# A change to a kernel

A Trainium2 kernel in Tile. Each change is traced through the code before it is run; then its result is given, and at the end why.

## The inputs

From the reference program:

~~~python
kernel_name = 'mk_adaln_d1_jaxref_r4_48d38d'
~~~

The reference program's inputs, by name, type and shape:

~~~text
L0_attn_x: float32 [4, 1024, 256]
L0_attn_w_qkv: float32 [768, 256]
L0_attn_b_qkv: float32 [768]
L0_attn_w_o: float32 [256, 256]
L0_attn_b_o: float32 [256]
L0_ffn_gate_weight: float32 [32, 256]
L0_ffn_e_score_correction_bias: float32 [32]
L0_ffn_experts_gate_up: float32 [32, 256, 256]
L0_ffn_experts_down: float32 [32, 256, 128]
L0_ffn_shared_gate_w: float32 [256, 256]
L0_ffn_shared_up_w: float32 [256, 256]
L0_ffn_shared_down_w: float32 [256, 256]
L0_c: float32 [4, 256]
L0_wmod: float32 [256, 1536]
~~~

## The kernel

This version passes the check below. Parts that the changes do not touch are left out, as marked.

~~~python
from contextlib import ExitStack
import concourse.bass as bass
import concourse.tile as tile
from concourse import mybir
from concourse.masks import make_identity
from concourse._compat import with_exitstack
F32 = mybir.dt.float32
I32 = mybir.dt.int32
AF = mybir.ActivationFunctionType
ALU = mybir.AluOpType
AX = mybir.AxisListType
P = 128
B, S, D = 4, 1024, 256
H, HD = 16, 16
NG = H // 4
VD = HD + 1
VW = H * VD + 15
VW += VW % 2
NT = B * S // P
TB = S // P
KK = D // P
E, I, TOP_K, N_GROUP, TOPK_GROUP = 32, 128, 6, 8, 4
GS = E // N_GROUP
GROUPS = ((0, 1, 2), (3,))
ROUTE_SCALE = 2.5
EPS = 1e-5
ROWS = [len(bs) * S * TOP_K for bs in GROUPS]
SURE = -(-(ROWS[0] - E * (P - 1)) // P) // 4 * 4
MOST = ROWS[0] // P
TAIL = sum(ROWS) // P
SUM = TAIL + E
XW = D + 16
ASIDE = (SUM + 1) * P
LOWEST = -3.0e38
TAKEN = 3.0e38
# ... lines 36 to 57 left out
):
    nc = tc.nc
    const = ctx.enter_context(tc.tile_pool(name="const", bufs=1))
    psum = ExitStack()
    ps1 = psum.enter_context(tc.tile_pool(name="ps1", bufs=7, space=bass.MemoryType.PSUM))
    ps2 = psum.enter_context(tc.tile_pool(name="ps2", bufs=1, space=bass.MemoryType.PSUM))
    def bank(name):
        return ps1.tile([P, 512], F32, tag="bank", name=name)
    x_sb = const.tile([P, NT, D], F32, name="x_sb")
    x_v = x.rearrange("(t p) d -> p t d", p=P)
    out_v = out.rearrange("(t p) d -> p t d", p=P)
    nc.sync.dma_start(out=x_sb[:, 0:TB, :], in_=x_v[:, 0:TB, :])
    ident = const.tile([P, P], F32, name="ident")
    make_identity(nc, ident)
    nhalf = const.tile([P, TB], F32, name="nhalf")
    nc.gpsimd.memset(nhalf, -0.5)
    sa = const.tile([P, KK, B], F32, name="sa")
    ca1 = const.tile([P, KK, B], F32, name="ca1")
    dram = ctx.enter_context(tc.tile_pool(name="dram", bufs=2, space=bass.MemoryType.DRAM))
    mod_rows = dram.tile([B, 4, D], F32, name="mod_rows", bufs=1)
    def run(*steps):
        steps = list(steps)
        while steps:
            for s in list(steps):
                if next(s, s) is s:
                    steps.remove(s)
    def chain(*parts):
        for p in parts:
            yield from p
    lnp = ctx.enter_context(tc.tile_pool(name="lnp", bufs=2))
    fr1 = ctx.enter_context(tc.tile_pool(name="fr1", bufs=1))
    fr2 = ctx.enter_context(tc.tile_pool(name="fr2", bufs=2))
    fr3 = ctx.enter_context(tc.tile_pool(name="fr3", bufs=3))
    fr4 = ctx.enter_context(tc.tile_pool(name="fr4", bufs=B))
    proj = ExitStack()
    prp = proj.enter_context(tc.tile_pool(name="prp", bufs=1, side="right"))
    wq_sb = prp.tile([P, KK, D], F32, name="wq_sb")
    wk_sb = prp.tile([P, KK, D], F32, name="wk_sb")
    wv_sb = prp.tile([P, KK, VW], F32, name="wv_sb")
    bq_sb = prp.tile([P, KK], F32, name="bq_sb")
    bk_sb = prp.tile([P, KK], F32, name="bk_sb")
    bv_sb = prp.tile([P, VW], F32, name="bv_sb")
    attn = ExitStack()
    ap3 = attn.enter_context(tc.tile_pool(name="ap3", bufs=3))
    wp = attn.enter_context(tc.tile_pool(name="wp", bufs=1))
    vp = attn.enter_context(tc.tile_pool(name="vp", bufs=2))
    with tc.tile_pool(name="setup", bufs=1) as sp:
        cT_sb = sp.tile([P, KK, B], F32, name="cT_sb")
        wmod_sb = sp.tile([P, KK, 6 * D], F32, name="wmod_sb")
# ... lines 107 to 113 left out
        for b in range(1, B):
            nc.sync.dma_start(
                out=x_sb[:, b * TB : (b + 1) * TB, :], in_=x_v[:, b * TB : (b + 1) * TB, :]
            )
        sc = sp.tile([P, KK, B], F32, name="sc")
# ... lines 119 to 135 left out
        rows = sp.tile([B, 4, D], F32, name="rows")
# ... lines 137 to 148 left out
        for part in (0, 3):
            row = rows[:, part, :]
            sgn = sp.tile([B, D], F32, name=f"sgn_{part}", tag="sgn")
            nc.vector.tensor_scalar(sgn, row, 0.0, 2.0, ALU.is_ge, ALU.mult)
            neg = sp.tile([B, D], F32, name=f"neg_{part}", tag="neg")
            nc.vector.tensor_scalar(neg, row, -1.0, 0.25, ALU.mult, ALU.max)
            nc.vector.tensor_max(row, row, neg)
            nc.vector.scalar_tensor_tensor(row, sgn, -1.0, row, ALU.add, ALU.mult)
        nc.sync.dma_start(out=mod_rows[:, :, :], in_=rows)
    def statistics_steps(t0, n, name, res):
        st = lnp.tile([P, TB, 6], F32, name=f"st_{name}_{t0}", tag="st")
        mv = lnp.tile([P, TB, 2], F32, name=f"mv_{name}_{t0}", tag="mv")
# ... lines 161 to 165 left out
        ve = lnp.tile([P, TB], F32, name=f"ve_{name}_{t0}", tag="ve")
        rstd = lnp.tile([P, TB], F32, name=f"rstd_{name}_{t0}", tag="rstd")
# ... lines 168 to 170 left out
    def layernorm_T(b, scale1, shift, dst):
# ... lines 172 to 175 left out
        for half in range(2):
            xn = fr2.tile([P, 4, D], F32, name=f"xn_{b}_{half}", tag="turn")
# ... lines 178 to 196 left out
    gate_sb = fr1.tile([P, KK, E], F32, name="gate_sb")
    eb_sb = fr1.tile([P, E], F32, name="eb_sb")
    nc.scalar.dma_start(out=gate_sb, in_=gateT)
    nc.scalar.dma_start(out=eb_sb, in_=ebias.partition_broadcast(P))
    ones = fr1.tile([P, P], F32, name="ones")
    nc.gpsimd.memset(ones, 1.0)
    before = fr1.tile([P, P], F32, name="before")
    nc.gpsimd.affine_select(
        before, ones, pattern=[[1, P]], compare_op=ALU.is_gt, fill=0.0, base=0,
        channel_multiplier=-1,
    )
    upto = fr1.tile([P, P], F32, name="upto")
# ... lines 209 to 212 left out
    going = fr1.tile([P, E * TB], F32, name="going")
    nc.gpsimd.memset(going, 1.0)
    nc.gpsimd.memset(going.rearrange("p (e t) -> p e t", t=TB)[:, :, 0:1], 0.0)
    thresholds = fr1.tile([E, NT], F32, name="thresholds")
    own = fr1.tile([P, SUM], F32, name="own")
    tails = fr1.tile([P, E], F32, name="tails")
    slots = fr1.tile([P, TOP_K], F32, name="slots")
    sources = fr1.tile([P, NT], F32, name="sources")
# ... lines 221 to 233 left out
    xd = dram.tile([SUM * P, XW], F32, name="xd", bufs=1)
    yd = dram.tile([ASIDE + sum(ROWS), D], F32, name="yd", bufs=1)
    paces, copies = [], []
    def after(instruction, names):
        for name in names:
            tc.add_manual_dep(
                instruction.ins, name,
                mybir.DependencyInfo(mybir.DependencyClass.Sync, mybir.DependencyReason.DATA),
                reason="order",
            )
    def clear_steps():
        zero = prp.tile([P, XW], F32, name="zero")
        nc.gpsimd.memset(zero, 0.0)
        rows = xd[SURE * P :, :].rearrange("(n r p) d -> n p r d", p=P, r=8)
        for i in range((SUM - SURE) // 8):
            clear = nc.scalar.dma_start(
                out=rows[i], in_=zero.unsqueeze(1).to_broadcast([P, 8, XW])
            )
            after(clear, paces[-1:])
            yield
    h2s, h2ds, chosens, combs, ranks, carries, counts, bases, placed = ({} for _ in range(9))
    places, weights, numbers, scatters, backs = ({} for _ in range(5))
    def temp(b, slot, a, c):
        t = fr1.tile([P, TB * (E + 8)], F32, name=f"temp_{b}_{slot}", tag=f"temp{slot}")
        return t[:, : a * c].rearrange("p (a c) -> p a c", c=c)
    def small(name, *shape, dtype=F32):
        return fr1.tile(list(shape), dtype, name=name, tag=name.split("_", 1)[0])
    def front_steps(b):
        mods = small(f"mods_{b}", P, 2, D)
        nc.sync.dma_start(out=mods, in_=mod_rows[b, 1:3, :].partition_broadcast(P))
        res = []
        h2d = h2ds[b] = dram.tile([S, D], F32, name=f"h2d_{b}", bufs=1)
        logits = temp(b, 0, TB, E)
        eng = nc.gpsimd if b + 1 < B else nc.vector
        for half in range(2):
# ... lines 269 to 278 left out
            if b == B - 1 and half == 0:
                rows = fr2.tile([P, 4, XW], F32, name=f"rows_{b}", tag="turn")
            else:
                if b not in h2s:
                    h2s[b] = fr2.tile([P, TB, XW], F32, name=f"h2_{b}", tag="h2")
                if b == B - 1:
                    nc.sync.dma_start(
                        out=h2s[b][:, :4, :D],
                        in_=h2d[: 4 * P, :].rearrange("(t p) d -> p t d", p=P),
                    )
                rows = h2s[b][:, t0 : t0 + 4, :]
            for t in range(4):
                h = rows[:, t, :D]
                x_t = x_sb[:, b * TB + t0 + t, :]
                if b == B - 1:
                    nc.scalar.activation(
                        h, x_t, AF.Identity, scale=rstd[:, t : t + 1], bias=shift[:, t : t + 1]
                    )
                else:
# ... lines 298 to 303 left out
            for _ in range(2):
                yield
            nc.sync.dma_start(out=tokens, in_=rows[:, :, :D])
            h2T = fr2.tile([P, KK, 512], F32, name=f"h2T_{b}_{half}", tag="turn")
            for kk in range(KK):
# ... lines 309 to 315 left out
            for i in range(0, 4, 2):
# ... lines 317 to 328 left out
                yield
        score = temp(b, 1, TB, E)
        nc.scalar.activation(score, logits, AF.Sigmoid)
        yield
        sfc = temp(b, 2, TB, E)
        nc.vector.tensor_add(sfc, score, eb_sb.unsqueeze(1).to_broadcast([P, TB, E]))
        gsc = small(f"gsc_{b}", P, TB, N_GROUP + 4)
# ... lines 336 to 352 left out
        nc.vector.tensor_scalar(gmask, grep[:, :, :N_GROUP], TAKEN, None, ALU.is_ge)
        msc = temp(b, 3, TB, E + 8)
        nc.gpsimd.memset(msc, LOWEST)
        mm = temp(b, 0, TB, E)
        nc.vector.tensor_mul(
            mm.rearrange("p t (g s) -> p t g s", s=GS),
# ... lines 359 to 368 left out
        nc.vector.memset(m8[:, :, TOP_K:], LOWEST)
        mrep = temp(b, 2, TB, E + 8)
        for t in range(TB):
            nc.vector.match_replace(mrep[:, t, :], m8[:, t, :], msc[:, t, :], TAKEN)
            if t % 4 == 3:
                yield
        chosen = chosens[b] = fr3.tile([P, E, TB], F32, name=f"chosen_{b}", tag="chosen")
        chosen_t = chosen.rearrange("p e t -> p t e")
        nc.vector.tensor_scalar(chosen_t, mrep[:, :, :E], TAKEN, None, ALU.is_ge)
        comb = combs[b] = fr3.tile([P, TB, E], F32, name=f"comb_{b}", tag="comb")
# ... lines 379 to 387 left out
        yield
        flat = chosen.rearrange("p e t -> p (e t)")
        sums = temp(b, 1, E, TB)
        nc.vector.tensor_tensor_scan(
            sums.rearrange("p e t -> p (e t)"), going, flat, 0.0, ALU.mult, ALU.add
        )
        earlier = temp(b, 2, 1, E * TB)[:, 0, :]
        nc.vector.tensor_sub(earlier, sums.rearrange("p e t -> p (e t)"), flat)
        yield
        pr = bank(f"pr_{b}")
        nc.tensor.matmul(pr[:, : E * TB], ones, earlier, start=True, stop=False)
        nc.tensor.matmul(pr[:, : E * TB], before, flat, start=False, stop=True)
        first = b == 0
        rank = ranks[b] = fr3.tile([P, E, TB], F32, name=f"rank_{b}", tag="rank")
# ... lines 402 to 414 left out
        carry = carries[b] = fr3.tile([P, E], F32, name=f"carry_{b}", tag="carry")
        count = counts[b] = fr3.tile([E, 1], F32, name=f"count_{b}", tag="count")
# ... lines 417 to 423 left out
    def count_blocks(gi, rows, n):
        above = small(f"above_{gi}", E, NT)[:, :n]
        nc.vector.tensor_scalar(above, thresholds[:, :n], rows, None, ALU.is_lt)
        need = fr1.tile([E, P], F32, name="need") if gi == 0 else temp(B, 2, 1, P)[:E, 0, :]
        nc.vector.tensor_reduce(need[:, 0:1], above, AX.X, ALU.add)
        nc.vector.tensor_scalar(need, ones[:E, :], need[:, 0:1], None, ALU.mult)
        return need
    needs, ends, bounds, deltas = [], [], [], []
    def base_steps(gi):
        rows = small(f"rows_{gi}", E, 2)
# ... lines 434 to 438 left out
        need = count_blocks(gi, rows[:, 0:1], (NT - TB, TB)[gi])
        needs.append(need)
        yield
        pb = bank(f"pb_{gi}")
        parts = [(need, before, upto)] + [(n, ones, ones) for n in needs[:gi]]
        for i, (n, to_all, to_own) in enumerate(parts):
            first, last = i == 0, i == len(parts) - 1
            nc.tensor.matmul(pb[:, :E], n, to_all[:E, :E], start=first, stop=last)
        for i, (n, to_all, to_own) in enumerate(parts):
            first, last = i == 0, i == len(parts) - 1
            nc.tensor.matmul(
                pb[:E, E : E + 1], to_own[:E, :E], n[:, 0:1], start=first, stop=last
# ... lines 451 to 453 left out
        base, bound, delta = (
            fr1.tile([P, E], F32, name=f"{name}_{gi}") for name in ("base", "bound", "delta")
# ... lines 456 to 462 left out
        else:
# ... lines 464 to 466 left out
            nc.vector.tensor_sub(delta, delta, tails)
        bounds.append(bound)
        deltas.append(delta)
        end = fr1.tile([E, 1], F32, name=f"end_{gi}")
        nc.vector.tensor_scalar(end, pb[:E, E : E + 1], float(P), None, ALU.mult)
        ends.append(end)
        yield
        s0, s1 = ((0, SURE), (SURE, TAIL))[gi]
        pe = bank(f"pe_{gi}")
        for i, end in enumerate(ends):
            past = temp(B + gi, i, 1, s1 - s0)[:E, 0, :]
            nc.vector.tensor_scalar(past, own[:E, s0:s1], end, None, ALU.is_ge)
            nc.tensor.matmul(
# ... lines 480 to 482 left out
        number = numbers[gi] = fr1.tile([1, s1 - s0], I32, name=f"number_{gi}")
        whose = pe[0:1, : s1 - s0]
        if gi == 1:
            again, whose = (temp(B, i, 1, s1 - s0)[0:1, 0, :] for i in (2, 3))
            nc.vector.tensor_scalar(again, pe[0:1, : s1 - s0], float(E), float(E), ALU.is_ge, ALU.mult)
            nc.vector.tensor_sub(whose, pe[0:1, : s1 - s0], again)
        nc.vector.tensor_scalar(number, whose, float(E - 1), float(2 * I), ALU.min, ALU.mult)
        yield
    def place_step(gi, b):
        place, far = temp(b, 1, E, TB), temp(b, 3, E, TB)
        for_all = [t.unsqueeze(2).to_broadcast([P, E, TB]) for t in (bounds[gi], deltas[gi], bases[gi])]
        nc.vector.tensor_tensor(far, ranks[b], for_all[0], ALU.is_ge)
        nc.vector.tensor_mul(far, far, for_all[1])
        nc.vector.tensor_add(place, ranks[b], for_all[2])
        nc.vector.tensor_add(place, place, far)
        nc.vector.tensor_mul(place, place, chosens[b])
        return place
    def place_steps(gi, bs):
        for b in bs:
            place = place_step(gi, b)
            p8 = placed[b] = fr4.tile([P, TB, 8], F32, name=f"p8_{b}", tag="p8")
            yield
            for t in range(TB):
                nc.vector.max(p8[:, t, :], place[:, :, t])
                if t % 4 == 3:
                    yield
            pi = places[b] = fr4.tile([P, TB, 8], I32, name=f"pi_{b}", tag="pi")
            nc.vector.tensor_scalar(pi, p8, -1.0, 0.0, ALU.add, ALU.max)
    def weight_steps(gi, b):
        place = place_step(gi, b)
        wk = weights[b] = fr4.tile([P, TB, 8], F32, name=f"wk_{b}", tag="wk")
        yield
        for k in range(TOP_K):
            is_k = temp(b, 2, TB, E)
            nc.vector.tensor_tensor(
                is_k, place.rearrange("p e t -> p t e"),
                placed[b][:, :, k : k + 1].to_broadcast([P, TB, E]), ALU.is_equal,
            )
            nc.vector.tensor_mul(is_k, is_k, combs[b])
            nc.vector.tensor_reduce(wk[:, :, k], is_k, AX.X, ALU.add)
            yield
    def scatter_steps(gi):
        scatters[gi] = []
        order = GROUPS[gi][1:] + GROUPS[gi][:1]
        for n, b in enumerate(order):
# ... lines 528 to 532 left out
            for t in range(TB):
                if t == 4 and n == 1:
                    c = order[2]
                    h2s[c] = fr2.tile([P, TB, XW], F32, name=f"h2_again_{c}", tag="h2")
# ... lines 537 to 539 left out
                for k in range(TOP_K):
                    i = nc.gpsimd.indirect_dma_start(
                        out=xd[:, :],
                        out_offset=bass.IndirectOffsetOnAxis(
                            ap=places[b][:, t, k : k + 1], axis=0
                        ),
                        in_=h2s[b][:, t, :], in_offset=None,
                    )
                    scatters[gi].append(i.ins.name)
                    tc.declare_no_dep(i.ins, group="scatter", reason="rows of their own")
                    tc.add_to_no_dep_group("scatter", i.ins)
                    if gi == 1:
                        tc.declare_no_dep(i.ins, group="later", reason="rows of the other group")
                        tc.add_to_no_dep_group("later", i.ins)
                    after(i, paces[-1:])
                    yield
    ap1 = attn.enter_context(tc.tile_pool(name="ap1", bufs=1))
    ap2 = attn.enter_context(tc.tile_pool(name="ap2", bufs=2))
    wo_sb = ap1.tile([P, KK, D], F32, name="wo_sb")
    bo_sb = ap1.tile([P, D], F32, name="bo_sb")
# ... lines 560 to 562 left out
    for i in range(3):
        qTs.append(wp.tile([P, S], F32, name=f"qT_{i}"))
        kTs.append(wp.tile([P, S], F32, name=f"kT_{i}"))
        nc.gpsimd.memset(kTs[i], 1.0)
    for i in range(2):
        mxs.append(wp.tile([P, TB, P], F32, name=f"mx_{i}"))
        nc.gpsimd.memset(mxs[i], 0.0)
    NU = B * NG
    NQ = 4 * TB
    hT, v_sb, qcs, kcs, parts, pTs, pos, ovs, ocs, rds, gas = ({} for _ in range(11))
    def hT_steps(b):
        hT[b] = prp.tile([P, KK, S], F32, name=f"hT_{b}", tag="hT")
        yield from layernorm_T(b, ca1, sa, hT[b])
    def v_step(b, i):
        t, cols = i // 2, slice(i % 2 * VW // 2, (i % 2 + 1) * VW // 2)
        if i == 0:
            v_sb[b] = vp.tile([P, TB, VW], F32, name=f"v_{b}", tag="v")
        pv = bank(f"pv_{b}_{i}")
        for kk in range(KK):
            nc.tensor.matmul(
                pv[:, : VW // 2], hT[b][:, kk, t * P : (t + 1) * P], wv_sb[:, kk, cols],
                start=(kk == 0), stop=(kk == KK - 1),
            )
        nc.vector.tensor_add(v_sb[b][:, t, cols], pv[:, : VW // 2], bv_sb[:, cols])
    def project(n, i):
        b, hg = divmod(n, NG)
        ch = hg // 2
        if i == 0:
            qcs[n] = prp.tile([P, S], F32, name=f"qc_{n}", tag="qc")
            kcs[n] = prp.tile([P, S], F32, name=f"kc_{n}", tag="kc")
        w, cols = (wq_sb, wk_sb)[i // 4], slice(i % 4 * 256, (i % 4 + 1) * 256)
        pq = bank(f"pq_{n}_{i}")
        for kk in range(KK):
# ... lines 596 to 599 left out
        if w is wq_sb:
            q_v = qcs[n].rearrange("p (j c a) -> p j c a", j=4, c=4)
            nc.scalar.activation(
                q_v[:, :, :, i % 4 * 16 : (i % 4 + 1) * 16],
                pq[:, :256].rearrange("p (a c j) -> p j c a", c=4, j=4),
                AF.Identity, bias=bq_sb[:, ch : ch + 1],
            )
        else:
            nc.scalar.activation(
                kcs[n][:, cols], pq[:, :256], AF.Identity, bias=bk_sb[:, ch : ch + 1]
            )
    def spread(n):
        nc.gpsimd.memset(qTs[n % 3], 0.0)
        for src, dst in ((qcs[n - n % 2], qTs[n % 3]), (kcs[n - n % 2], kTs[n % 3])):
            for g in range(4):
                r0 = (n % 2 * 4 + g) * HD
                nc.sync.dma_start(out=dst[32 * g : 32 * g + HD, :], in_=src[r0 : r0 + HD, :])
    def maxima(n, m):
        if m == 0:
            parts[n] = vp.tile([P, 2, TB, 4], F32, name=f"part_{n}", tag="part")
# ... lines 620 to 630 left out
    def take_off_maxima(n, half):
        mx, part, qT = mxs[n % 2], parts[n], qTs[n % 3]
        tiles = slice(4 * half, 4 * half + 4)
        nc.vector.tensor_max(
            mx[:, tiles, :].rearrange("p i (g r) -> p i g r", r=32)[:, :, :, HD],
            part[:, 0, tiles, :], part[:, 1, tiles, :],
        )
        pmx = bank(f"pmx_{n}_{half}")
        for i in range(4):
            nc.tensor.transpose(pmx[:, i * P : (i + 1) * P], mx[:, half * 4 + i, :], ident)
        cols = slice(half * 512, (half + 1) * 512)
        nc.vector.tensor_sub(qT[:, cols], qT[:, cols], pmx)
    def exponentials(n, m):
        half, kc, pr = m // 16, m // 2 % TB, 1 - m % 2
        if m % 2 == 0:
            pTs[n, half, kc] = ap3.tile([P, 4, 512], F32, name=f"pT_{n}_{half}_{kc}", tag="pT")
        for g in (2 * pr, 2 * pr + 1):
# ... lines 648 to 653 left out
            )
            e = nc.scalar.activation(pTs[n, half, kc][:, g, :], s2, AF.Exp, scale=1.0 / HD**0.5)
            yield
        paces.append(e.ins.name)
    def values(n, half, kc):
        b, hg = divmod(n, NG)
        if kc == 0:
            pos[n, half] = ps2.tile([P, 512], F32, name=f"po_{n}_{half}", tag="po")
        for g in range(4):
            v0 = (hg * 4 + g) * VD
            nc.tensor.matmul(
                pos[n, half][32 * g : 32 * g + 32, :],
                v_sb[b][:, kc, v0 : v0 + 32], pTs[n, half, kc][:, g, :],
                start=(kc == 0), stop=(kc == TB - 1),
            )
    def take_values(n, half):
        if half == 0:
            ovs[n] = ap2.tile([P, 2, 512], F32, name=f"ov_{n}", tag="ov")
        nc.vector.tensor_copy(ovs[n][:, half, :], pos[n, half])
    def gather(n):
        b = n // NG
        if n % NG == 0:
            gas[b] = ap2.tile([P, D], F32, name=f"ga_{b}", tag="ga")
            nc.sync.dma_start(out=gas[b], in_=mod_rows[b, 0, :].partition_broadcast(P))
        sums = ap2.tile([64, 64], F32, name=f"sums_{n}", tag="sums")
        sums_v = sums.rearrange("(r g) a -> g r a", g=4)
        for g in range(4):
            nc.sync.dma_start(
                out=sums_v[g],
                in_=ovs[n][32 * g + HD : 32 * g + VD, :, :].rearrange(
# ... lines 684 to 686 left out
        od = dram.tile([2, 8, HD, 4, 64], F32, name=f"od_{n}", tag="od")
        for g in range(4):
            nc.sync.dma_start(
                out=od[:, :, :, g, :].rearrange("k r d a -> d (k r) a"),
                in_=ovs[n][32 * g : 32 * g + HD, :, :].rearrange("d i (r a) -> d (i r) a", a=64),
            )
        ocs[n] = ap2.tile([P, 2, 4, 64], F32, name=f"oc_{n}", tag="oc")
        nc.sync.dma_start(
            out=ocs[n].rearrange("p k g a -> p k (g a)"),
            in_=od.rearrange("k r d g a -> (r d) k (g a)"),
        )
        nc.vector.reciprocal(sums, sums)
        inv = dram.tile([2, 8, 4, 64], F32, name=f"inv_{n}", tag="inv")
        nc.sync.dma_start(out=inv.rearrange("k r g a -> (k r g) a"), in_=sums)
        rds[n] = ap1.tile([P, 2, 4, 64], F32, name=f"rd_{n}", tag="rd")
        for r in range(8):
            nc.sync.dma_start(
                out=rds[n][r * HD : (r + 1) * HD, :, :, :].rearrange("d k g a -> d k (g a)"),
                in_=inv[:, r, :, :].rearrange("k g a -> k (g a)").partition_broadcast(HD),
            )
    def beside(n):
        return nc.gpsimd if n < NU - 4 else nc.vector
    def normalize(n):
        beside(n).tensor_mul(
            ocs[n].rearrange("p k g a -> p (k g a)"), ocs[n].rearrange("p k g a -> p (k g a)"),
            rds[n].rearrange("p k g a -> p (k g a)"),
        )
    def project_out(n, i):
# ... lines 715 to 723 left out
        tmp = ap2.tile([P, D], F32, name=f"tmp_{n}_{i}", tag="tmp")
# ... lines 725 to 730 left out
    def load_gb(b):
        if b not in gbs:
            gbs[b] = f2.tile([P, D], F32, name=f"gb_{b}", tag="gb")
            nc.sync.dma_start(out=gbs[b], in_=mod_rows[b, 3, :].partition_broadcast(P))
        return gbs[b]
    def four_tiles(name, src, queue):
        xg = fr2.tile([P, 4, XW], F32, name=f"xg_{name}", tag="turn")
        return xg, queue.dma_start(out=xg[:, :, : src.shape[2]], in_=src)
    def turned(name, xg):
        pt = bank(f"px_{name}").rearrange("p (k j r) -> p k j r", k=KK, j=2)
        for j in range(2):
            for kk in range(KK):
                nc.tensor.transpose(pt[:, kk, j, :], xg[:, j, kk * P : (kk + 1) * P], ident)
        xT = f2.tile([P, KK, 2, P], F32, name=f"xT_{name}", tag="xT")
        nc.scalar.copy(xT, pt)
        return xT
    def shared_steps(items, stores=()):
        halves = [(b, n // 2) for b, n in items if n % 2 == 0]
        xg, xT = {}, {}
        def load(k):
            if k < len(halves):
                b, h = halves[k]
                hv = h2ds[b].rearrange("(n j p) d -> n p j d", p=P, j=4)
                xg[b, h] = four_tiles(f"sh_{b}_{h}", hv[h], nc.scalar if k else nc.sync)[0]
        def turn(k):
            if k < len(items):
                b, n = items[k]
                rows = xg[b, n // 2][:, n % 2 * 2 : n % 2 * 2 + 2, :D]
                xT[k] = turned(f"sh_{b}_{n}", rows)
        def up(k):
            if k % 2 == 0:
# ... lines 762 to 765 left out
            for s in range(2):
                gu = bank(f"gu_{b}_{n}_{s}").rearrange("p (j r) -> p j r", j=2)
                for j in range(2):
                    for kk in range(KK):
                        nc.tensor.matmul(
                            gu[:, j, :], sw1[:, s, kk, j * I : (j + 1) * I],
                            xT[k][:, kk, :, :].rearrange("p j r -> p (j r)"),
                            start=(kk == 0), stop=(kk == KK - 1),
                        )
                sg = f2.tile([P, 256], F32, name=f"ssg_{b}_{n}_{s}", tag="sg")
                paces.append(nc.scalar.activation(sg, gu[:, 0, :], AF.Silu).ins.name)
                a = f2.tile([P, 256], F32, name=f"sa_{b}_{n}_{s}", tag=("a", "aT")[s])
                nc.vector.tensor_mul(a, sg, gu[:, 1, :])
                acts[k].append(a)
                yield
        def down(k):
# ... lines 782 to 791 left out
            so = f3.tile([P, 2, D], F32, name=f"so_{b}_{n}", tag="y")
# ... lines 793 to 796 left out
            i = nc.vector.tensor_add(x_sb[:, t : t + 2, :], x_sb[:, t : t + 2, :], so)
            copies.append(i.ins.name)
            if b in stores:
                nc.sync.dma_start(out=out_v[:, t : t + 2, :], in_=x_sb[:, t : t + 2, :])
        acts = {}
        load(0)
        yield
        turn(0)
        for k in range(len(items)):
            yield from up(k)
            if k > 0:
                down(k - 1)
            yield
        down(len(items) - 1)
    def expert_steps(gi):
        xv = xd.rearrange("(n j p) d -> n p j d", p=P, j=4)
        backs[gi] = []
        fours = (
            range(SURE // 4),
            [*range(TAIL // 4, SUM // 4), *range(SURE // 4, MOST // 4), *range(MOST // 4, TAIL // 4)],
        )[gi]
        n_pairs = len(fours) * 2
        xg, xT, aT, ex, to = {}, {}, {}, {}, {}
        def load(m):
            f = fours[m]
            xg[m], ins = four_tiles(f"{gi}_{m}", xv[f], nc.sync)
            if gi == 0:
                tc.declare_no_dep(ins.ins, group="later", reason="rows of the other group")
                tc.add_to_no_dep_group("later", ins.ins)
            for g in range(gi + 1):
                assert len(scatters[g]) == len(GROUPS[g]) * TB * TOP_K
                after(ins, scatters[g])
        def address(m):
            slot = f4.tile([P, 4, TOP_K], F32, name=f"slot_{gi}_{m}", tag="slot")
# ... lines 831 to 834 left out
            )
            after(i, copies[-1:])
            nc.vector.tensor_mul(slot, slot, slots.unsqueeze(1).to_broadcast([P, 4, TOP_K]))
            number = f4.tile([P, 4], F32, name=f"slotn_{gi}_{m}", tag="slotn")
            nc.vector.tensor_reduce(number, slot, AX.X, ALU.add)
            nc.vector.tensor_add(number, number, xg[m][:, :, D + 8])
            to[m] = f4.tile([P, 4], I32, name=f"to_{gi}_{m}", tag="to")
            f = fours[m]
            nc.vector.tensor_max(to[m], number, own[:, 4 * f : 4 * f + 4])
        def turn(n):
            xT[n] = turned(f"{gi}_{n}", xg[n // 2][:, n % 2 * 2 : n % 2 * 2 + 2, :D])
        def up(n):
            ex[n] = []
            for j in range(2):
                i = 4 * fours[n // 2] + n % 2 * 2 + j
                if i >= TAIL:
                    ex[n].append((i - TAIL) * 2 * I)
                    continue
                i -= gi * SURE
                reg = regs[2 * (n % 3) + j]
                nc.tensor.reg_load(reg, numbers[gi][0:1, i : i + 1])
                ex[n].append(nc.tensor.snap(reg, min_val=0, max_val=(E - 1) * 2 * I))
            pg = bank(f"pg_{gi}_{n}").rearrange("p (j i) -> p j i", j=2)
            for j in range(2):
                for kk in range(KK):
                    nc.tensor.matmul(
                        pg[:, j, :], xT[n][:, kk, j, :],
                        wgu[:, kk, bass.ds(ex[n][j], 2 * I)],
                        start=(kk == 0), stop=(kk == KK - 1),
                    )
            sg = f2.tile([P, 2, I], F32, name=f"sg_{gi}_{n}", tag="sg")
            paces.append(nc.scalar.activation(sg, pg[:, :, :I], AF.Silu).ins.name)
            a = f2.tile([P, 2, I], F32, name=f"a_{gi}_{n}", tag="a")
            nc.vector.tensor_mul(a, sg, pg[:, :, I:])
            return a
        def turn_back(n, a):
            pt = bank(f"pa_{gi}_{n}")
            for j in range(2):
                nc.tensor.transpose(pt[:, j * P : (j + 1) * P], a[:, j, :], ident)
            aT[n] = f2.tile([P, 2, P], F32, name=f"aT_{gi}_{n}", tag="aT")
            i = nc.vector.tensor_copy(aT[n], pt[:, : 2 * P].rearrange("p (j r) -> p j r", j=2))
            copies.append(i.ins.name)
        def down(n):
            py = bank(f"py_{gi}_{n}").rearrange("p (j d) -> p j d", j=2)
            for j in range(2):
                nc.tensor.matmul(
                    py[:, j, :], aT[n][:, j, :], wdn[:, bass.ds(ex[n][j], D)],
                    start=True, stop=True,
                )
            y = f3.tile([P, 2, D], F32, name=f"y_{gi}_{n}", tag="y")
            nc.scalar.copy(y, py)
            for j in range(2):
# ... lines 887 to 890 left out
                    ),
                    in_=y[:, j, :], in_offset=None,
                )
                backs[gi].append(i.ins.name)
                tc.declare_no_dep(i.ins, group="back", reason="rows of their own")
                tc.add_to_no_dep_group("back", i.ins)
                if gi == 1 and n >= (MOST - SURE + E) // 2:
                    tc.declare_no_dep(i.ins, group="last", reason="rows of the other group")
                    tc.add_to_no_dep_group("last", i.ins)
        load(0)
        if gi == 1:
            yield
        load(1)
        turn(0)
        turn(1)
        address(0)
        load(2)
        a = {}
        for n in range(n_pairs + 2):
            if n < n_pairs:
                a[n] = up(n)
            if n + 2 < n_pairs:
                turn(n + 2)
            if 0 <= n - 1 < n_pairs:
                turn_back(n - 1, a[n - 1])
            if n > 1:
                down(n - 2)
            if n % 2 and n + 1 < n_pairs:
                address(n // 2 + 1)
                if n + 5 < n_pairs:
                    load(n // 2 + 3)
            yield
    ring = []
    n_ring = 0
    def combine_steps():
        yv = yd[ASIDE:, :].rearrange("(t p k) d -> t p k d", p=P, k=TOP_K)
        summed, done = [], []
        def finish(t, acc):
            nc.vector.tensor_add(x_sb[:, t, :], x_sb[:, t, :], acc)
            done.append(t)
            if len(done) > 1:
                store()
        def store():
            t = done.pop(0)
            nc.sync.dma_start(out=out_v[:, t, :], in_=x_sb[:, t, :])
        tiles = [(b, t) for b in range(B) for t in range(TB)]
        pieces = [[] for _ in tiles]
        def load(k, i):
            nonlocal n_ring
            if k < len(tiles):
                b, t = tiles[k]
                gi = int(b in GROUPS[1])
                of_blocks = backs[0] + backs[1][: (MOST - SURE + E, SUM - SURE)[gi]]
                assert len(of_blocks) == (MOST + E, SUM)[gi]
                pieces[k].append(ring[n_ring % len(ring)])
                n_ring += 1
                ins = nc.sync.dma_start(
                    out=pieces[k][i], in_=yv[b * TB + t, :, 2 * i : 2 * i + 2, :]
                )
                if gi == 0:
                    tc.declare_no_dep(ins.ins, group="last", reason="rows of the other group")
                    tc.add_to_no_dep_group("last", ins.ins)
                after(ins, of_blocks)
        def by_tensor(m, b, t, acc, gb):
            diag = (
                f2.tile([P, 4, P], F32, name=f"diag_{m}", tag="xT"),
                f2.tile([P, 2, P], F32, name=f"diag2_{m}", tag="a"),
            )
            pd = bank(f"pd_{m}")
            for k in range(TOP_K):
                d = diag[k // 4][:, k % 4, :]
                nc.scalar.activation(d, ident, AF.Identity, scale=weights[b][:, t, k : k + 1])
            for k in range(TOP_K):
                nc.tensor.matmul(
                    pd[:, :D], diag[k // 4][:, k % 4, :], pieces[m][k // 2][:, k % 2, :],
                    start=(k == 0), stop=(k == TOP_K - 1),
                )
            nc.vector.tensor_mul(acc, pd[:, :D], gb)
        for k, i in ((0, 0), (0, 1), (0, 2), (1, 0), (1, 1)):
            load(k, i)
        yield
        for m, (b, t) in enumerate(tiles):
            if t == 0:
                gb = fp.tile([P, D], F32, name=f"gc_{b}", tag="gc")
                nc.sync.dma_start(out=gb, in_=mod_rows[b, 3, :].partition_broadcast(P))
            acc = pieces[m][0][:, 0, :]
            if m % 2 and not blocks_left:
                by_tensor(m, b, t, acc, gb)
                summed.append((b * TB + t, acc))
                if len(summed) > 1:
                    finish(*summed.pop(0))
                for k, i in ((m + 1, 2), (m + 2, 0), (m + 2, 1)):
                    load(k, i)
                yield
                continue
            nc.scalar.activation(acc, acc, AF.Identity, scale=weights[b][:, t, 0:1])
            for k in range(1, TOP_K):
                if k == 4:
                    yield
                i = nc.vector.scalar_tensor_tensor(
                    acc, pieces[m][k // 2][:, k % 2, :], weights[b][:, t, k : k + 1], acc,
                    ALU.mult, ALU.add,
                )
                if k % 3 == 1:
                    after(i, copies[-1:])
            nc.gpsimd.tensor_mul(acc, acc, gb)
            summed.append((b * TB + t, acc))
            if len(summed) > 1:
                finish(*summed.pop(0))
            for k, i in ((m + 1, 2), (m + 2, 0), (m + 2, 1)):
                load(k, i)
            yield
        finish(*summed.pop(0))
        store()
    jobs = {}
    def at(quad, fn, *args):
        jobs.setdefault(quad, []).append(lambda: fn(*args))
    for b in range(B):
        q = NQ * NG * b
        if b > 0:
            steps = hT_steps(b)
            for k in (10, 11, 12, 13, 14, 15, 16, 17, 25, 26, 27, 29, 31):
                at(q - 3 * NQ + k, lambda s=steps: next(s, None))
            for i in range(8):
                at(q - (2 - i // 4) * NQ + 3 + 2 * (i % 4), project, NG * b, i)
            for i in range(16):
                at(q - (2 - i // 6) * NQ + 11 + 2 * (i % 6) + (i % 6 > 3) * 6, v_step, b, i)
            at(q - NQ + 12, spread, NG * b)
        else:
            for i in range(16):
                at(2 * i + 1, v_step, 0, i)
        for i in range(8):
            at(q + (i // 4) * NQ + 3 + 2 * (i % 4), project, NG * b + 2, i)
        at(q + 2, spread, NG * b + 1)
        at(q + NQ + 12, spread, NG * b + 2)
        at(q + 2 * NQ + 2, spread, NG * b + 3)
    for n in range(NU):
        q = NQ * n
        at(q + 19, take_off_maxima, n, 0)
        at(q + NQ + 1, take_off_maxima, n, 1)
        at(q + NQ + 18, take_values, n, 0)
        last = q + 2 * NQ + 2
        at(last, take_values, n, 1)
        at(last, gather, n)
        if n < NU - 1:
# ... lines 1036 to 1039 left out
    for k in range((SUM - SURE) // 8):
        at(NQ + 8 + 16 * k, lambda: next(clear, None))
    fronts = {b: front_steps(b) for b in range(B)}
    def both(*steps):
        steps = list(steps)
        while steps:
            for s in list(steps):
                if next(s, s) is s:
                    steps.remove(s)
            yield
# ... lines 1050 to 1052 left out
    for b in range(2):
        for k in range(4 * NQ):
            at(NQ * (NG * b + 5) + 25 + k, lambda s=fronts[b]: next(s, None))
    def third(k):
        for _ in range(2 if k > 14 and k % 2 else 1):
            if next(routing, routing) is routing:
                next(placing, None)
                n_scatters = 1 if k >= NQ * NU - NQ * (NG * 2 + 5) - 25 or k % 2 else 2
                for _ in range(n_scatters):
                    next(scattering, None)
                break
    for k in range(13):
        at(NQ * (NG * 2 + 3) + 30 + 2 * k, lambda: next(fronts[2], None))
    n_quads = NQ * (NU + 1) + 3
    for k in range(n_quads - NQ * (NG * 2 + 5) - 25):
        at(NQ * (NG * 2 + 5) + 25 + k, third, k)
    for k in range(13):
        at(NQ * NU + 2 + 2 * k, lambda: next(fronts[3], None))
    def switch():
        nonlocal fp, f2, f3, f4, sw1, sw2
        proj.close()
        fp, f2, f3, f4 = (
            ctx.enter_context(
                tc.tile_pool(name=f"f{n}", bufs=n, side="right", reuse_waits="tile")
# ... lines 1077 to 1079 left out
        sw1 = fp.tile([P, 2, KK, 2 * I], F32, name="sw1")
        sw2 = fp.tile([P, 2, D], F32, name="sw2")
        nc.sync.dma_start(out=sw1, in_=sguT.rearrange("s p k i -> p s k i"))
        nc.sync.dma_start(out=sw2, in_=sdnT.rearrange("s p d -> p s d"))
        for b in range(2):
            load_gb(b)
    fp = f2 = f3 = f4 = sw1 = sw2 = None
    at(NQ * NU + 1, switch)
    at(NQ * NU + 28, lambda: next(shared, None))
    shared = shared_steps([(n // 4, n % 4) for n in range(10)])
    run(hT_steps(0))
    for i in range(8):
        project(0, i)
    spread(0)
    for quad in range(n_quads):
        products = []
        n, m = divmod(quad - NQ, NQ)
        if 0 <= n < NU:
            products.append(exponentials(n, m))
        n, m = divmod(quad, NQ)
        if n < NU:
            products.append(maxima(n, m))
        run(*products)
        n, m = divmod(quad - NQ - 4, NQ)
        if 0 <= n < NU and m % 2 == 0:
            values(n, m // 16, m // 2 % TB)
        for job in jobs.get(quad, ()):
            job()
    psum.close()
    ps1 = ctx.enter_context(
        tc.tile_pool(name="ps1f", bufs=8, space=bass.MemoryType.PSUM, reuse_waits="tile")
# ... lines 1111 to 1114 left out
    for n, _ in enumerate(shared):
        if n < 8:
            next(weighing, None)
        elif n == 8:
            normalize(NU - 1)
        elif n == 10:
            for i in range(2):
                project_out(NU - 1, i)
            attn.close()
            wide = ctx.enter_context(tc.tile_pool(name="wide", bufs=1, reuse_waits="tile"))
            wgu = wide.tile([P, KK, E * 2 * I], F32, name="wgu")
            wdn = wide.tile([P, E * D], F32, name="wdn")
            assert D == 2 * I
            for q in range(4):
                w = slice(q * E * D // 4, (q + 1) * E * D // 4)
                for kk in range(KK):
                    nc.sync.dma_start(out=wgu[:, kk, w], in_=guT[:, kk, w])
                nc.sync.dma_start(out=wdn[:, w], in_=dnT[:, w])
        elif n > 10:
            next(routing, None)
        for _ in range(1 + (n % 4 > 0)):
            next(scattering, None)
    run(scattering)
    weighing = chain(weighing, weight_steps(0, 1), weight_steps(0, 2))
    n = 0
    for k, _ in enumerate(expert_steps(0)):
        if next(routing, routing) is not routing:
            if k % 2:
                next(routing, None)
        else:
            next(weighing, None)
            n += 1
            if n % 8 < 5:
                next(sending, None)
    shared = shared_steps([(2, 2), (2, 3), (3, 0), (3, 1)], ())
    blocks = expert_steps(1)
    for n, _ in enumerate(shared):
        for _ in range(2):
            next(sending, None)
        next(weighing, None)
        if n == 9:
            run(sending)
            next(blocks)
    weighing = chain(weighing, weight_steps(1, 3))
    for i in range(2):
        rows = fr2.tile([P, TB, XW], F32, name=f"y_rows_{i}", tag="h2")
        ring.extend(rows[:, j : j + 2, :D] for j in range(0, TB, 2))
    combining = None
    blocks_left = True
    for k, _ in enumerate(blocks):
        next(weighing, None)
        if combining is None and len(backs[1]) >= MOST - SURE + E:
            combining = combine_steps()
        if combining is not None:
            for _ in range(1 + k % 2):
                next(combining, None)
    blocks_left = False
    for n, _ in enumerate(shared_steps([(3, 2), (3, 3)])):
        for _ in range(2):
            next(combining, None)
    run(combining)
def _layout(i):
    import numpy as np
    f = {k: np.asarray(v) for k, v in i.items()}
    def chunks(a):
        return a.reshape(KK, P, -1).transpose(1, 0, 2)
    qkv = f["L0_attn_w_qkv"].reshape(H, 3, HD, D)
    qkv_b = f["L0_attn_b_qkv"].reshape(H, 3, HD)
    wv = np.zeros((D, VW), np.float32)
    wv[:, : H * VD].reshape(D, H, VD)[:, :, :HD] = qkv[:, 2].transpose(2, 0, 1)
    bv = np.zeros((1, VW), np.float32)
    bv[0, : H * VD].reshape(H, VD)[:, :HD] = qkv_b[:, 2]
    bv[0, : H * VD].reshape(H, VD)[:, HD] = 1.0
    wo = f["L0_attn_w_o"].T.reshape(4, 4, HD, D).transpose(1, 0, 2, 3)
    gu = f["L0_ffn_experts_gate_up"].transpose(0, 2, 1)
    sg, su = f["L0_ffn_shared_gate_w"], f["L0_ffn_shared_up_w"]
    sgu = np.stack([np.concatenate([sg[s], su[s]]).T for s in (slice(0, I), slice(I, 2 * I))])
    return {
        "x": f["L0_attn_x"].reshape(NT * P, D),
        "cT": chunks(f["L0_c"].T),
        "wmod": chunks(f["L0_wmod"]),
        "wqT": chunks(qkv[:, 0].reshape(D, D).T),
        "wkT": chunks(qkv[:, 1].reshape(D, D).T),
        "wvT": chunks(wv),
        "bq": qkv_b[:, 0].reshape(KK, P).T,
        "bk": qkv_b[:, 1].reshape(KK, P).T,
        "bv": bv,
        "woT": chunks(wo.reshape(D, D)),
        "bo": f["L0_attn_b_o"].reshape(1, D),
        "gateT": chunks(f["L0_ffn_gate_weight"].T),
        "ebias": f["L0_ffn_e_score_correction_bias"].reshape(1, E),
        "guT": gu.reshape(E, KK, P, 2 * I).transpose(2, 1, 0, 3).reshape(P, KK, -1),
        "dnT": f["L0_ffn_experts_down"].transpose(2, 0, 1).reshape(I, -1),
        "sguT": sgu.reshape(2, KK, P, 2 * I).transpose(0, 2, 1, 3),
        "sdnT": f["L0_ffn_shared_down_w"].T.reshape(2, I, D),
    }
def kernel(**inputs):
# ... lines 1212 to 1216 left out
    for name, a in _layout(inputs).items():
        a = np.ascontiguousarray(a)
        arrays[f"in_{name}_dram"] = a
        args.append(
            nc.dram_tensor(
# ... lines 1222 to 1224 left out
    args.append(nc.dram_tensor("out_dram", (NT * P, D), F32, kind="ExternalOutput").ap())
# ... lines 1226 to 1230 left out
~~~

## The check

Each version is built for the chip and then run in the instruction-level simulator with its race detector on. The run must end, and the outputs must be finite and agree with the reference within bounds. A version can fail by a data race, a semaphore race, a deadlock, NaN or inf, wrong values, a read of memory that it has not written, or a refusal by the build. The simulator fills memory that was never written with NaN and refuses most reads of bytes that still belong to an earlier tile. Tile gives a tile its slot at its first write; tiles of one tag take their slots in the order in which the code first writes them, while other ready work may be reordered; a deadlock over slots is found when the kernel is built. The race detector takes semaphore waits and drains, with what follows from them, as order. Queue order serves between TensorE's matmuls and transposes, except in the row-tile case below; on another engine it does not order a compute instruction's write after an earlier compute instruction's read, whatever the distance. It also counts as data races, when nothing orders them, two engines on one PSUM bank and 32-partition quadrant, reads included; two matmuls from different row tiles of one tiling mode into one bank and quadrant; and two Pool instructions in which different Q7 cores both read or both write the same 16 partitions, the cores being counted from each operand's start partition. A wait on an engine's compute instruction covers its earlier compute instructions. Most reads of SBUF or PSUM bytes last written under another tensor's name are refused, padding included.

## Change 1, to the kernel above

~~~diff
--- before.py
+++ after.py
@@ -920,6 +920,7 @@
                 if n + 5 < n_pairs:
                     load(n // 2 + 3)
             yield
+    rest = []
     ring = []
     n_ring = 0
     def combine_steps():
@@ -937,7 +938,7 @@
         pieces = [[] for _ in tiles]
         def load(k, i):
             nonlocal n_ring
-            if k < len(tiles):
+            if k < len(tiles) and len(pieces[k]) <= i:
                 b, t = tiles[k]
                 gi = int(b in GROUPS[1])
                 of_blocks = backs[0] + backs[1][: (MOST - SURE + E, SUM - SURE)[gi]]
@@ -966,6 +967,17 @@
                     start=(k == 0), stop=(k == TOP_K - 1),
                 )
             nc.vector.tensor_mul(acc, pd[:, :D], gb)
+        def load_rest():
+            flat = [wgu[:, kk, :] for kk in range(KK)] + [wdn]
+            places = [w[:, c * 1536 : (c + 1) * 1536] for w in flat for c in range(E * D // 1536)]
+            for k, (b, t) in enumerate(tiles):
+                n = len(pieces[k])
+                if n < 3:
+                    rows = places.pop(0).rearrange("p (k d) -> p k d", d=D)[:, 2 * n :, :]
+                    pieces[k].extend(rows[:, 2 * i : 2 * i + 2, :] for i in range(3 - n))
+                    ins = nc.sync.dma_start(out=rows, in_=yv[b * TB + t, :, 2 * n :, :])
+                    after(ins, backs[0] + backs[1])
+        rest.append(load_rest)
         for k, i in ((0, 0), (0, 1), (0, 2), (1, 0), (1, 1)):
             load(k, i)
         yield
@@ -973,17 +985,19 @@
             if t == 0:
                 gb = fp.tile([P, D], F32, name=f"gc_{b}", tag="gc")
                 nc.sync.dma_start(out=gb, in_=mod_rows[b, 3, :].partition_broadcast(P))
-            acc = pieces[m][0][:, 0, :]
+            acc = temp(B + 1 + m, m % 4, 1, D)[:, 0, :]
             if m % 2 and not blocks_left:
                 by_tensor(m, b, t, acc, gb)
                 summed.append((b * TB + t, acc))
-                if len(summed) > 1:
+                if len(summed) > 2:
                     finish(*summed.pop(0))
                 for k, i in ((m + 1, 2), (m + 2, 0), (m + 2, 1)):
                     load(k, i)
                 yield
                 continue
-            nc.scalar.activation(acc, acc, AF.Identity, scale=weights[b][:, t, 0:1])
+            nc.scalar.activation(
+                acc, pieces[m][0][:, 0, :], AF.Identity, scale=weights[b][:, t, 0:1]
+            )
             for k in range(1, TOP_K):
                 if k == 4:
                     yield
@@ -995,12 +1009,13 @@
                     after(i, copies[-1:])
             nc.gpsimd.tensor_mul(acc, acc, gb)
             summed.append((b * TB + t, acc))
-            if len(summed) > 1:
+            if len(summed) > 2:
                 finish(*summed.pop(0))
             for k, i in ((m + 1, 2), (m + 2, 0), (m + 2, 1)):
                 load(k, i)
             yield
-        finish(*summed.pop(0))
+        while summed:
+            finish(*summed.pop(0))
         store()
     jobs = {}
     def at(quad, fn, *args):
@@ -1144,15 +1159,15 @@
         else:
             next(weighing, None)
             n += 1
-            if n % 8 < 5:
+            if n % 8 < 7:
                 next(sending, None)
-    shared = shared_steps([(2, 2), (2, 3), (3, 0), (3, 1)], ())
+    shared = shared_steps([(2, 2), (2, 3)], ())
     blocks = expert_steps(1)
     for n, _ in enumerate(shared):
         for _ in range(2):
             next(sending, None)
         next(weighing, None)
-        if n == 9:
+        if n == 4:
             run(sending)
             next(blocks)
     weighing = chain(weighing, weight_steps(1, 3))
@@ -1169,9 +1184,9 @@
             for _ in range(1 + k % 2):
                 next(combining, None)
     blocks_left = False
-    for n, _ in enumerate(shared_steps([(3, 2), (3, 3)])):
-        for _ in range(2):
-            next(combining, None)
+    rest[0]()
+    for n, _ in enumerate(shared_steps([(3, 0), (3, 1), (3, 2), (3, 3)])):
+        next(combining, None)
     run(combining)
 def _layout(i):
     import numpy as np
~~~

### Trace

1. The hunks in order:
   - `rest = []` is a new Python list.
   - `load` gains the guard `len(pieces[k]) <= i`.
   - `load_rest` builds 1536-column places in `wgu` and `wdn` and issues one DMA per unfinished tile from `yv`, with `after(ins, backs[0] + backs[1])`.
   - `acc` moves from `pieces[m][0][:, 0, :]` to `temp(B + 1 + m, m % 4, 1, D)`, tags temp0 to temp3 of `fr1`. The first activation now reads the piece and writes `acc`.
   - `summed` is held to 2 instead of 1 and drained at the end.
   - `sending` runs on 7 of 8 steps.
   - The middle `shared_steps` shrinks to (2,2), (2,3), with `run(sending)` at n == 4.
   - The end calls `rest[0]()`, runs four shared items instead of two, and takes one combining step per yield instead of two.

2. Constants. ROWS[0] = 18432, SURE = 112, MOST = 144, TAIL = 192, SUM = 224. The second group's `fours` has 8 + 8 + 12 = 28 entries, so `n_pairs` = 56 and the main loop yields for n = 0..57. `next(blocks)` takes the early yield, so k in the `blocks` loop equals n.

3. Where does combining stand when the blocks end? `len(backs[1]) >= 64` first holds after `down(31)`, at k = 33. From 33 to 57 there are 13 odd k (two steps) and 12 even k (one step): 38 steps. The first reaches the yield after the five initial loads. With `blocks_left` true each tile costs two steps, so steps 2 to 37 finish tiles 0 to 17. Step 38 stops tile 18 at `if k == 4: yield`.

4. Are there enough places in `load_rest`? Each of the three flats has 8192 columns, and 8192 // 1536 = 5, so 15 places. Tile 18 has three pieces, tile 19 has two, and tiles 20 to 31 have none: 13 places. For tile 19, n = 2 gives `rows` as [P, 2, D] against `yv[19, :, 4:, :]`, which matches. For tile 20, n = 0 and three pieces come from [P, 6, D]. Later `load` calls meet a length of 3 and do nothing. This closes.

5. Can the DMA overwrite weights still in use? Every read of `wgu` and `wdn` by the experts is traced before `rest[0]()`, and the writes go to the same tiles by name, so Tile records write-after-read edges. The reads of `yv` wait for every scatter through `after(ins, backs[0] + backs[1])`. All `down` calls, up to `down(55)`, are traced by then.

6. Is the new `acc` lawful? A temp tile has 8 * 40 = 320 columns and D = 256. After tile m is appended, tile m-2 is finished, so at most three accumulators are open across four tags. Slot m % 4 last held m-4, finished during m-2. GpSimd touches SBUF only. The other late users of temp1 to temp3 are the `weight_steps`. Weights (0,1), (0,2) and (1,3) take 7 steps each, 21 in all; the seven shared steps and the 34 `blocks` steps up to k = 33 give 41. The initial `weighing` is left out, but its eight earlier steps match one such generator. No clash shows.

7. The shorter middle section: two items yield 1 + 2 * 3 = 7 times, so n == 4 is reached. `run(sending)` completes the 48 scatters that `load(0)` asserts. The xg tiles at that point are one shared half and one block load, within the two "turn" slots.

8. Next, the final interleaving. `shared_steps` does `load(0)`, yields (n = 0), does `turn(0)`, then enters `up(0)`, which yields once after s = 0 (n = 1) and once after s = 1 (n = 2). The loop yields again at n = 3. Step 39 of combining, at n = 0, ends tile 18. Step 40, at n = 1, starts tile 19: `m % 2 and not blocks_left` is true, so `by_tensor(19, ...)` is traced between s = 0 and s = 1 of `up(0)`.

9. Which "xT" tiles are live there? `xT[0]` was written by `turn(0)`, and the s = 1 matmuls still have to read it. `up` has left-out lines before its `for s` loop. The rest of `up` and the driving loop are printed and contain no `turn(1)`. `down` is also partly left out, but `down(0)` is called only after `up(1)`, which reads `xT[1]`. The call for item 1 must therefore lie in the opening of `up(0)`, so `xT[1]` is also first written before n = 1 and is read only in `up(1)`.

10. Question: can `diag_19` get a slot? It is `f2.tile([P, 4, P], ..., tag="xT")`, and `f2` is made with `bufs=n`, two. Both slots hold `xT[0]` and `xT[1]`. The first write of `diag_19`, the activation on `ident`, must wait until one is released. The earlier release is `xT[0]`, after the s = 1 matmuls into `gu_3_0_1`.

11. Could the scheduler simply move those matmuls ahead? `gu_3_0_1` and `pd_19` are both `bank` tiles with tag "bank", whose first writes keep code order. `pd_19` is first written by the k = 0 matmul of `by_tensor`, whose stationary operand is `diag[0][:, 0, :]`. So `gu_3_0_1` cannot be first written before `pd_19`, even with free banks. The circle is: diag_19 waits for release of `xT[0]`; that waits for the s = 1 matmuls in `gu_3_0_1`; that waits for the first write of `pd_19`; that waits for diag_19. Releasing `xT[1]` instead needs the banks of `up(1)`, later still.

12. Does this argument wrongly condemn the version before? There two steps per yield put tile 19 at n = 0, before `turn(0)`. Tile 20 takes both steps at n = 1, tile 21 falls at n = 2, after s = 1, tile 23 at n = 3, and tile 24 takes n = 4. Tile 25 comes at n = 5, after s = 1 of the last item. No diagonal falls between s = 0 and s = 1 of item 0, so a slot of "xT" can always be freed. The pace of one step per yield creates the new position.

13. Is the "a" tag a second case? `diag2` can find two shared activations live, but the first write of `pd` needs only `diag`, so `down` can get its bank and release one. That case alone makes no circle, and the old n = 5 had it too.

14. Weighing: the new weight-area DMAs, temp accumulators and counts all close. The slot circle at tile 19 depends on no timing, only on the order of first writes and on where `turn(1)` must sit. It is met while the kernel is built, before any value could be wrong. The forecast is a deadlock over slots.

Verdict before the run: it deadlocks (chance of passing: 8 in 100).

### Result

The version deadlocked.

~~~text
DeadlockException: Deadlock detected!
Tile gc_3_16736 (needed by I-16737, InstDMACopy from kernel.py::987) is waiting for a slot of tag 'gc' of pool 'f1' (bufs=1); all of that tag's slots are held by gc_2_16485.
Tile diag_19_16591 (needed by I-16594, InstActivation from kernel.py::963) is waiting for a slot of tag 'xT' of pool 'f2' (bufs=2); all of that tag's slots are held by xT_sh_3_0_16570, xT_sh_3_1_16579.
Tile temp_31_2_16793 (needed by I-16794, InstActivation from kernel.py::998) is waiting for a slot of tag 'temp2' of pool 'fr1' (bufs=1); all of that tag's slots are held by temp_27_2_16672.
Tile temp_33_0_16838 (needed by I-16839, InstActivation from kernel.py::998) is waiting for a slot of tag 'temp0' of pool 'fr1' (bufs=1); all of that tag's slots are held by temp_29_0_16738.
If the tiles on a line above must be live at the same time, raise bufs= for their tag or give some of them another tag.
  line 1241, in kernel: with tile.TileContext(nc) as tc:
~~~

## Trying a fix

Steps 10 and 11 found it: `diag_19` waits for tag 'xT', whose two slots `xT_sh_3_0` and `xT_sh_3_1` hold. One extra step at n == 0 puts tile 19 before `turn(0)` and later odd tiles at item ends, since two tiles and one item both take three steps.

~~~diff
--- before.py
+++ after.py
@@ -1187,5 +1187,6 @@
     rest[0]()
     for n, _ in enumerate(shared_steps([(3, 0), (3, 1), (3, 2), (3, 3)])):
-        next(combining, None)
+        for _ in range(1 + (n == 0)):
+            next(combining, None)
     run(combining)
 def _layout(i):
~~~

Tiles 19, 21, 23, 25 and 27 fall at n = 0, 3, 6, 9 and 12, where at most one "xT" and one "a" tile of the shared items is live. Tile 24 is finished at n = 11, after `down(0)` before n = 6, so `x_sb` keeps its order of additions. No space is added. The remaining risk is a fault in the never-run loads into `wgu` and `wdn`, hidden so far by the deadlock. Chance of passing: 83 in 100.

The patched version passed the check.

The run confirms that moving tile 19 ahead of `turn(0)`, and with it the later odd tiles to item ends, cures the fault for the check, though the patched version was not run on a chip. It gives up one step per yield at n == 0 only. The placing depends on where combining stands when the blocks end, here 38 steps in and inside the even tile 18. That one "xT" tile is live at item ends rests on left-out lines of `up`. The tags in `by_tensor` are another place to mend.

## Why change 1 failed

Tiles of one tag are first written in code order, so `diag_19`, waiting for an "xT" slot, holds back `pd_19` and with it every later first write of tag "bank". Among these is `gu_3_0_1`, whose matmuls must run before `xT[0]` is released. While all slots of its tag are held, a slot is thus safe to ask for only if some holder can be released without anything that waits behind the requester. Before the change, two steps per yield kept odd tiles from falling between the two halves of item 0.

On a chip. The build stops while the instructions are being ordered, so no program exists and nothing reaches a chip.

On a chip. The build stops while the instructions are being ordered, so no program exists and nothing reaches a chip.

The trace in hindsight. Steps 8 to 11 decided it and hold. The recount agrees: 13 × 2 + 12 = 38 steps, 13 places needed of 15, and `down(31)` at k = 33. Step 9 inferred from left-out lines that `turn(1)` comes in the opening of `up(0)`; the second holder in the message bears that out. Step 6 estimated the left-out initial `weighing`; the patched version met no clash there. The message does not name the bank edge of step 11, but the pass after a change of position alone agrees with it. The waits for 'gc', 'temp2' and 'temp0' in the message went away with the same change, so they were no separate fault.

To carry over. When a change alters how two generators interleave, or their pace, and they share a pool tag, find each point where one asks for a slot while all of them are held. Then check whether some holder can be released without an instruction held behind the requester, be it by data or by the first-write order of any tag.
